# A change to a kernel

A Trainium2 kernel in raw Bass for eight cores. Each change is traced through the code before it is run; then its result is given, and at the end why.

## The inputs

From the reference program:

~~~python
kernel_name = 'mk_metaformer_d1_conv_nhwc512_r4_8652d1'
~~~

The reference program's inputs, by name, type and shape, before any split over the cores:

~~~text
x: float32 [32, 56, 56, 128]
L0_conv_w1: float32 [1, 1, 128, 64]
L0_conv_g1: float32 [64]
L0_conv_b1: float32 [64]
L0_conv_m1: float32 [64]
L0_conv_v1: float32 [64]
L0_conv_w2: float32 [3, 3, 2, 64]
L0_conv_g2: float32 [64]
L0_conv_b2: float32 [64]
L0_conv_m2: float32 [64]
L0_conv_v2: float32 [64]
L0_conv_w3: float32 [1, 1, 64, 128]
L0_conv_g3: float32 [128]
L0_conv_b3: float32 [128]
L0_conv_m3: float32 [128]
L0_conv_v3: float32 [128]
L0_ffn_Wa: float32 [3, 40, 40]
L0_ffn_ba: float32 [3, 40]
L0_ffn_Ws: float32 [3, 40, 40]
L0_ffn_bs: float32 [3, 40]
~~~

## The kernel

This version passes the check below. Parts that the changes do not touch are left out, as marked.

~~~python
from contextlib import ExitStack
import numpy as np
import concourse.bass as bass
from concourse import mybir
F32 = mybir.dt.float32
BF16 = mybir.dt.bfloat16
ALU = mybir.AluOpType
ACT = mybir.ActivationFunctionType
AX_X = mybir.AxisListType.X
P = 128
CORES = 8
BATCH_ALL, HEIGHT, WIDTH, C = 32, 56, 56, 128
BATCH = BATCH_ALL // CORES
CM = 64
HALF = CM // 2
PAIRS = BATCH // 2
NJ, NQ = 7, 8
NPAIR = (NJ + 1) // 2
NK, NO = 4, 2
RING = HEIGHT // (NK * NO)
GROUPS = PAIRS * RING
NT = NJ * P
NH = NT // NO
WPAD = 2
WROW = NJ * NQ * 2
WSLOT = WPAD + WROW
WLEN = RING * NK * WSLOT + 2 * WPAD
WIN_ROWS = (1, 2, 0, 3)
GE = 40
UNITS = 3
U0 = GE + 1
U1 = GE + 2
FW = 32
FB = UNITS * FW
NB = 3
NOUT = 6
YROWS = 32
YSTEP = 11
NIBBLE = 16
BN_EPS = 0.001
LN1_EPS, LN2_EPS = 1e-6, 1e-5
ROUND = float(2 ** 23)
BIG = float(2 ** 100)
F_NIB, F_HI, F_MID, F_LO, F_ONE, F_OFF = 0, 9, 15, 19, 21, 24
BEHIND = 5
ACT_TILES, ACT_FIRST, FIRST = 3, 2, 5
BASE_TILES, LAST_TILES, LAST = 1, 0, 4
LAST_FREE = 3
WARM = 6
KEEP_WARM = 5
STEPS = GROUPS + 12
FILLED, DRAINS = 6, 14
N_VAR = 1
N_LN = N_VAR + 4
N_RS = 3
N_FEAT = 17
F_READ = 5
N_POST = 10
K_ID, K_W16, K_IOTA, K_EPS, K_NHALF, K_PART = 0, 128, 176, 192, 206, 207
K_END = K_PART + 3
E_BN = K_END
E_W1 = E_BN + 4 * 4
EARLY = E_W1 + CM
L_V2 = 0
L_W3 = L_V2 + 2 * 3 * 2 * HALF
L_L0 = L_W3 + C
L_L1 = L_L0 + 2 * 2 * U0
L_L2 = L_L1 + 2 * UNITS * U1
LATE = L_L2 + (2 * NB - 1) * YROWS
def build(nc, x, early, late, out):
    ctx = ExitStack()
    with ctx:
        def sb(name, shape, dt=F32):
            return ctx.enter_context(nc.sbuf_tensor(name, shape, dt))
        def sem(name):
            return ctx.enter_context(nc.semaphore(name))
# ... lines 77 to 107 left out
        o_sb = sb("o_sb", [P, RING, NJ, C])
        feat = sb("feat", [P, RING, NB * FB], BF16)
        picks = sb("picks", [P, RING, NJ, 2])
        stats = sb("stats", [P, RING, 2, 2 * NPAIR, 3])
        rs_sb = sb("rs_sb", [P, RING, 4, 2 * NJ])
        std = sb("std", [P, 2 * NJ])
        inv = sb("inv", [P, 2 * NJ])
        half_sq = sb("half_sq", [P, 2 * NJ])
        near_one = sb("near_one", [P, 2 * NJ])
        veps = sb("veps", [P, RING, 2 * NJ])
        tvar = sb("tvar", [P, NJ])
        thr = sb("thr", [P, NJ])
        cen = sb("cen", [P, NJ, 2])
        yv = sb("yv", [P, NJ, 2])
        flags = sb("flags", [P, NJ, 64], BF16)
        hits = sb("hits", [P, NJ, 3 * NIBBLE], BF16)
        first_bf = sb("first_bf", [P, 3 * NIBBLE], BF16)
        best = sb("best", [P, NJ, 3])
        some = sb("some", [P, NJ, 3])
        rest = sb("rest", [P, NJ, 2])
        notadd = sb("notadd", [P, NJ])
        ft_sb = sb("ft_sb", [FB, 2, NB * P], BF16)
        h0_sb = sb("h0_sb", [UNITS * U0, 3, 4 * P])
        h1_sb = sb("h1_sb", [UNITS * U1, 5 * P])
        yt_sb = sb("yt_sb", [NB * YROWS, P])
        both = sb("both", [P, NJ, 3, 2])
        ysel = sb("ysel", [P, NJ, 3])
# ... lines 135 to 139 left out
        pt = ctx.enter_context(nc.psum_tensor("pt", [P, 1024], F32))
        p3 = ctx.enter_context(nc.psum_tensor("p3", [P, 1024], F32))
        p1 = ctx.enter_context(nc.psum_tensor("p1", [P, 512], F32))
        p2 = ctx.enter_context(nc.psum_tensor("p2", [P, 512], F32))
        ph0 = ctx.enter_context(nc.psum_tensor("ph0", [P, 512], F32))
        pm = ctx.enter_context(nc.psum_tensor("pm", [P, 512], F32))
        ph1 = pm
        pyt = p1[0:NB * YROWS, 0:P]
        py = pt[:, NT:NT + NB * YROWS]
# ... lines 149 to 156 left out
        setup_steps = sem("setup_steps")
# ... lines 158 to 161 left out
        std_ready = sem("std_ready")
        rs_steps = sem("rs_steps")
        z_ready = sem("z_ready")
        zt_psum = sem("zt_psum")
        zt_ready = sem("zt_ready")
        c1_psum = sem("c1_psum")
        win_ready = sem("win_ready")
        c2_psum = sem("c2_psum")
        h2_ready = sem("h2_ready")
        c3_psum = sem("c3_psum")
        x1_steps = sem("x1_steps")
        feat_steps = sem("feat_steps")
        ft_psum = sem("ft_psum")
        ft_ready = sem("ft_ready")
        h0_psum = sem("h0_psum")
        h0_ready = sem("h0_ready")
        h1_psum = sem("h1_psum")
        h1_ready = sem("h1_ready")
        yt_psum = sem("yt_psum")
        yt_ready = sem("yt_ready")
        y_psum = sem("y_psum")
        base_ready = sem("base_ready")
        base_act_ready = sem("base_act_ready")
        z_act_ready = sem("z_act_ready")
        post_steps = sem("post_steps")
        BN3_DIAG = 3
        CONV3_SETUP = BN3_DIAG + 1 + 2 * NO
        N_SETUP = CONV3_SETUP + 9 + UNITS + 2
        N_BN = 5
        N_CLEARED = 7
        BN_SCALE1, BN_SCALE2, BN_SCALE3 = 0, 2, 3
        def at(g, count, stage, *part):
            if 0 <= g < count:
                stage(g, *part)
        def base_tiles(g):
            return LAST_TILES if g >= GROUPS - LAST else BASE_TILES
        def act_tiles(g):
            return ACT_FIRST if 1 <= g < FIRST else ACT_TILES
        def feature_rows(g):
            return (p2 if g >= GROUPS - LAST_FREE else ph0)[0:FB, 0:NB * P // 2].bitcast(BF16)
        def layer0_bank(g, c):
            return p3[:, 512:1024] if c == 1 and g >= GROUPS - LAST_FREE else ph0
        with nc.Block() as block:
            @block.sync
            def _(sp):
                def load(g):
                    pair, v = divmod(g, RING)
                    if g >= RING:
                        sp.wait_ge(x1_steps, 2 * (g - RING + 1))
                    if g == 2:
                        sp.dma_start(late_sb[:], late).then_inc(late_loaded, 16)
                    sp.dma_start(x_sb[:, v].rearrange("p j c -> p (j c)"), x[g]).then_inc(x_loaded[v], 16)
                def copy_rows(g):
                    pair, v = divmod(g, RING)
                    sp.wait_ge(win_ready, 2 * g + 2)
                    k = NK * v
                    n = NK - 1 if v == RING - 1 else NK
                    sp.dma_start(win[CM:CM + HALF, :, WSLOT * (k + 1):WSLOT * (k + 1 + n)],
                                 win[HALF:CM, :, WSLOT * k:WSLOT * (k + n)]).then_inc(rows_copied[v], 16)
                    n = 1 if v == 0 else 0
                    sp.dma_start(win[CM + HALF:P, :, WSLOT * (k - 1 + n):WSLOT * (k + NK - 1)],
                                 win[0:HALF, :, WSLOT * (k + n):WSLOT * (k + NK)]).then_inc(rows_copied[v], 16)
                def store(g):
                    pair, v = divmod(g, RING)
                    sp.wait_ge(post_steps, N_POST * (g + 1))
                    sp.dma_start(out[g], o_sb[:, v].rearrange("p j c -> p (j c)")).then_inc(out_stored[v], 16)
                for step in range(STEPS):
                    if step < FILLED:
                        at(step, GROUPS, load)
                        at(step - 4, GROUPS, copy_rows)
                    elif step < DRAINS:
                        at(step, GROUPS, load)
                        at(step - 4, GROUPS, copy_rows)
                        at(step - 11, GROUPS, store)
                    else:
                        at(step - 4, GROUPS, copy_rows)
                        at(step - 11, GROUPS, store)
                for v in range(RING):
                    sp.wait_ge(out_stored[v], 16 * PAIRS)
            @block.tensor
            def _(pe):
                def warm_up(_):
                    for n in range(WARM):
                        nc.tensor.matmul(pm[:].rearrange("p (n c) -> p n c", c=P), ones[:], ones[:, None, :].to_broadcast([P, 4, P]),
                                         start=True, stop=True)
                def keep_warm(_):
                    nc.tensor.matmul(pm[:, 0:2 * P].rearrange("p (n c) -> p n c", c=P), ones[:], ones[:, None, :].to_broadcast([P, 2, P]),
                                     start=True, stop=True)
# ... lines 250 to 252 left out
                def spread_conv3(_):
                    pe.wait_ge(setup_steps, BN3_DIAG)
                    nc.tensor.matmul(p3[:, 0:2 * C], ones[:], diag[:], start=True, stop=True).then_inc(bn3_psum, 1)
                def transpose(g):
                    v = g % RING
                    pe.wait_ge(z_ready, g + 1)
                    pe.wait_ge(z_act_ready, g + 1)
                    if g >= 1:
                        pe.wait_ge(zt_ready, g)
                    shown = g - 8
                    if shown >= 0:
                        pe.wait_ge(post_steps, N_POST * shown + 1)
                    for j in range(NJ):
                        last = nc.tensor.transpose(pt[:, P * j:P * j + P], z_sb[:, v, j], ident)
                    last.then_inc(zt_psum, 1)
# ... lines 268 to 304 left out
                def conv3(g):
                    v = g % RING
                    pe.wait_ge(h2_ready, 2 * (g + 1))
                    if g == 0:
                        pe.wait_ge(setup_steps, CONV3_SETUP)
                    if g >= 1:
                        pe.wait_ge(x1_steps, 2 * g - 1)
                    for j in range(NJ):
                        for o in range(NO):
                            last = nc.tensor.matmul(p3[CM * o:CM * o + CM, P * j:P * j + P], h2_sb[:, j, o], w3_sb[:, o],
                                                    start=True, stop=True)
                    last.then_inc(c3_psum, 1)
                def features(g):
                    v = g % RING
                    pe.wait_ge(feat_steps, N_FEAT * (g + 1))
                    if g == 0:
                        pe.wait_ge(setup_steps, N_SETUP)
                    if g >= GROUPS - LAST_FREE:
                        pe.wait_ge(h2_ready, 2 * GROUPS)
                        pe.wait_ge(ft_ready, g)
                    elif g >= 1:
                        pe.wait_ge(h0_ready, 3 * g)
                    for b in range(NB):
                        last = nc.tensor.transpose(feature_rows(g)[:, P * b:P * b + P], feat[:, v, FB * b:FB * b + FB], ident_bf[:])
                    last.then_inc(ft_psum, 1)
                def cols(c):
                    return (0, 2 * P) if c < 2 else (2 * P, P)
                def layer0(g, c):
# ... lines 333 to 347 left out
                def layer1(g, c):
                    if c == 0 and g >= 1:
                        pe.wait_ge(h1_ready, 2 * g)
                    if c == 2:
                        pe.wait_ge(h1_ready, 2 * g + 1)
                    pe.wait_ge(h0_ready, 3 * g + c + 1)
                    lo, n = cols(c)
                    first = 2 * P if c == 1 else 0
                    for p in range(2):
                        last = nc.tensor.matmul(ph1[0:UNITS * U1, first:first + n], l1_sb[:, p], h0_sb[:, c, n * p:n * p + n],
                                                start=(p == 0), stop=(p == 1))
                    last.then_inc(h1_psum, 1)
# ... lines 360 to 372 left out
                def outputs(g):
                    v = g % RING
                    pe.wait_ge(yt_ready, g + 1)
                    if g >= 1:
                        pe.wait_ge(post_steps, N_POST * (g - 1) + 1)
                    t = min(g + 7, GROUPS - 1)
                    if t >= 0:
                        pe.wait_ge(zt_ready, t + 1)
                    nc.tensor.transpose(py, yt_sb[:], ident[0:NB * YROWS, 0:NB * YROWS]).then_inc(y_psum, 1)
# ... lines 382 to 425 left out
            def _(act):
                act.dma_start(early_sb[:], early).then_inc(early_loaded, 16)
                act.wait_ge(warm_ready, 1)
                nc.scalar.activation(warm[:], warm[:], ACT.Sqrt)
                def zt_out(g):
                    v = g % RING
                    act.wait_ge(zt_psum, g + 1)
                    if g >= RING:
                        act.wait_ge(c1_psum, g - RING + 1)
                    nc.scalar.copy(zt_sb[:, v].rearrange("p j t -> p (j t)"), pt[:, 0:NT]).then_inc(zt_ready, 1)
                def win_out(g, h):
                    v = g % RING
                    if h == 0:
                        act.wait_ge(c1_psum, g + 1)
                        if g == 0:
                            act.wait_ge(bn_folded, N_BN)
                            act.wait_ge(rings_cleared, N_CLEARED)
                        if g >= RING - 1:
                            act.wait_ge(c2_psum, g - RING + 2)
                    block = slice(CM * h, CM * h + CM)
                    dst = win[0:CM, h, WSLOT * NK * v:WSLOT * NK * (v + 1)].rearrange("p (k a) -> p k a", a=WSLOT)[:, :, WPAD:]
# ... lines 447 to 449 left out
                def h2_out(g):
                    v = g % RING
                    act.wait_ge(c2_psum, g + 1)
                    if g >= 1:
                        act.wait_ge(c3_psum, g)
                    for o in range(NO):
                        rows = slice(CM * o, CM * o + CM)
                        nc.scalar.activation(h2_sb[rows, :, o].rearrange("p j (a k) -> p j a k", k=NK),
                                             p2[rows, 0:NH].rearrange("p (k j a) -> p j a k", k=NK, j=NJ), ACT.Relu,
                                             scale=bn_scale[rows, BN_SCALE2:BN_SCALE2 + 1],
                                             bias=bn_bias[rows, BN_SCALE2:BN_SCALE2 + 1]).then_inc(h2_ready, 1)
                def normalise_act(g, part):
                    v = g % RING
                    if part == 0:
                        act.wait_ge(rs_steps, N_RS * (g + 1))
                        if g >= RING:
                            act.wait_ge(x1_steps, 2 * (g - RING + 1))
                    for j in range(1) if part == 0 else range(1, act_tiles(g)):
                        last = nc.scalar.activation(z_sb[:, v, j], x_sb[:, v, j], ACT.Identity,
                                                    scale=rs_sb[:, v, 0, j:j + 1], bias=rs_sb[:, v, 1, j:j + 1])
                    if part == 1:
                        last.then_inc(z_act_ready, 1)
                def base_act(g, part):
                    v = g % RING
                    w = (v + BEHIND) % RING
                    if part == 0:
                        act.wait_ge(rs_steps, N_RS * (g + BEHIND + 1))
                        act.wait_ge(feat_steps, N_FEAT * g + F_READ)
                    half = (base_tiles(g) + 1) // 2
                    for j in range(half) if part == 0 else range(half, base_tiles(g)):
                        nc.scalar.activation(o_sb[:, v, j], o_sb[:, v, j], ACT.Identity,
                                             scale=rs_sb[:, w, 2, NJ + j:NJ + j + 1],
                                             bias=rs_sb[:, w, 1, NJ + j:NJ + j + 1]).then_inc(base_act_ready, 1)
                def ft_out(g):
                    v = g % RING
                    act.wait_ge(ft_psum, g + 1)
                    if g >= 2:
                        act.wait_ge(h0_psum, 3 * (g - 1))
                    nc.scalar.copy(ft_sb[:, g % 2], feature_rows(g)).then_inc(ft_ready, 1)
                def h0_out(g, c):
                    v = g % RING
                    n = 4 * P if c < 2 else 2 * P
                    act.wait_ge(h0_psum, 3 * g + c + 1)
                    if g >= 1:
                        act.wait_ge(h1_psum, 3 * (g - 1) + c + 1)
                    nc.scalar.activation(h0_sb[:, c, 0:n], layer0_bank(g, c)[0:UNITS * U0, 0:n], ACT.Relu).then_inc(h0_ready, 1)
                def h1_out(g, part):
                    lo, n = ((0, 4 * P), (4 * P, P))[part]
                    act.wait_ge(h1_psum, 3 * g + 2 + part)
                    if g >= 1:
                        act.wait_ge(yt_psum, g)
                    nc.scalar.activation(h1_sb[:, lo:lo + n], ph1[0:UNITS * U1, 0:n], ACT.Relu).then_inc(h1_ready, 1)
                def yt_out(g):
                    v = g % RING
                    act.wait_ge(yt_psum, g + 1)
                    if g >= 1:
                        act.wait_ge(y_psum, g)
                    nc.scalar.copy(yt_sb[:], pyt).then_inc(yt_ready, 1)
                def roots(n):
                    w = n % RING
                    act.wait_ge(ln_steps, N_LN * n + N_VAR)
                    nc.scalar.activation(std[:], veps[:, w], ACT.Sqrt).then_inc(std_ready, 1)
                for step in range(STEPS):
# ... lines 513 to 555 left out
            def _(pool):
                nc.gpsimd.memset(ones[:], 1.0).then_inc(rings_cleared, 1)
                pads = win[:, :, WSLOT:-WSLOT - 2 * WPAD].rearrange("p h (k a) -> p h k a", a=WSLOT)[:, :, :, 0:WPAD]
                nc.gpsimd.memset(pads, 0.0).then_inc(rings_cleared, 1)
                nc.gpsimd.memset(win[:, :, 0:WSLOT], 0.0).then_inc(rings_cleared, 1)
                nc.gpsimd.memset(win[:, :, -WSLOT - 2 * WPAD:], 0.0).then_inc(rings_cleared, 1)
                nc.gpsimd.memset(feat[:], 0.0).then_inc(rings_cleared, 1)
                nc.gpsimd.memset(h2_sb[:], 0.0).then_inc(rings_cleared, 1)
                nc.gpsimd.memset(l0_sb[:], 0.0).then_inc(rings_cleared, 1)
                pool.wait_ge(early_loaded, 16)
                gain, shift, mean, var = (bn_sb[:, n] for n in range(4))
                nc.gpsimd.tensor_scalar(bn_tmp[:], var, 1.0, BN_EPS, ALU.mult, ALU.add).then_inc(bn_folded, 1)
                pool.wait_ge(bn_folded, 1)
                nc.gpsimd.tensor_tensor(bn_bias[:], bn_tmp[:], neg_half.to_broadcast([P, 4]), ALU.pow).then_inc(bn_folded, 1)
                pool.wait_ge(bn_folded, 2)
                nc.gpsimd.tensor_tensor(bn_scale[:], bn_bias[:], gain, ALU.mult).then_inc(bn_folded, 1)
                pool.wait_ge(bn_folded, 3)
                nc.gpsimd.tensor_tensor(bn_tmp[:], bn_scale[:], mean, ALU.mult).then_inc(bn_folded, 1)
                pool.wait_ge(bn_folded, 4)
                nc.gpsimd.tensor_tensor(bn_bias[:], shift, bn_tmp[:], ALU.subtract).then_inc(bn_folded, 1)
                def scales(n):
                    w = n % RING
                    pool.wait_ge(ln_steps, N_LN * (n + 1))
                    nc.gpsimd.tensor_scalar(rs_sb[:, w, 3].rearrange("p (n j) -> p n j", n=2), stats[:, w, :, 0:NJ, 1], -1.0, 1.0,
                                            ALU.mult, ALU.mult).then_inc(rs_steps, 1)
                    nc.gpsimd.tensor_scalar(rs_sb[:, w, 2], rs_sb[:, w, 0], 1.0, 1.0, ALU.mult, ALU.add).then_inc(rs_steps, 1)
                    pool.wait_ge(rs_steps, N_RS * n + 1)
                    nc.gpsimd.tensor_tensor(rs_sb[:, w, 1], rs_sb[:, w, 0], rs_sb[:, w, 3], ALU.mult).then_inc(rs_steps, 1)
                def base_pool(g, part):
                    v = g % RING
                    w = (v + BEHIND) % RING
                    if part == 0:
                        pool.wait_ge(rs_steps, N_RS * (g + BEHIND + 1))
                        pool.wait_ge(feat_steps, N_FEAT * g + F_READ)
                    first = base_tiles(g)
                    half = (first + NJ) // 2
                    for j in range(first, half) if part == 0 else range(half, NJ):
                        last = nc.gpsimd.tensor_scalar(o_sb[:, v, j], o_sb[:, v, j], rs_sb[:, w, 2, NJ + j:NJ + j + 1],
                                                       rs_sb[:, w, 1, NJ + j:NJ + j + 1], ALU.mult, ALU.add)
                    if part == 1:
                        last.then_inc(base_ready, 1)
                def normalise(g):
                    v = g % RING
                    pool.wait_ge(rs_steps, N_RS * (g + 1))
                    if g >= RING:
                        pool.wait_ge(x1_steps, 2 * (g - RING + 1))
                    pool.nop(nofuse=True)
                    for j in range(act_tiles(g), NJ):
                        last = nc.gpsimd.tensor_scalar(z_sb[:, v, j], x_sb[:, v, j], rs_sb[:, v, 0, j:j + 1],
                                                       rs_sb[:, v, 1, j:j + 1], ALU.mult, ALU.add)
                    last.then_inc(z_ready, 1)
                for step in range(STEPS):
                    if step < FILLED:
                        at(step, GROUPS + BEHIND, scales)
                        at(step, GROUPS, normalise)
                    elif step < DRAINS:
                        at(step - 8, GROUPS, base_pool, 1)
                        at(step, GROUPS + BEHIND, scales)
                        at(step, GROUPS, normalise)
                        at(step - 7, GROUPS, base_pool, 0)
                    else:
                        at(step - 8, GROUPS, base_pool, 1)
                        at(step, GROUPS + BEHIND, scales)
                        at(step - 7, GROUPS, base_pool, 0)
            @block.vector
            def _(dve):
                nc.vector.memset(warm[:], 1.0).then_inc(warm_ready, 1)
                nc.vector.memset(stats[:], 0.0).then_inc(setup_steps, 1)
                dve.wait_ge(setup_steps, 1)
                def fold_conv3(_):
                    dve.wait_ge(bn_folded, N_BN)
                    nc.vector.tensor_scalar(diag[:, 0:C], ident, bn_scale[:, BN_SCALE3:BN_SCALE3 + 1], None, ALU.mult).then_inc(setup_steps, 1)
                    nc.vector.tensor_scalar(diag[:, C:2 * C], ident, bn_bias[:, BN_SCALE3:BN_SCALE3 + 1], None, ALU.mult).then_inc(setup_steps, 1)
                def split_conv3(_):
                    k = BN3_DIAG
                    dve.wait_ge(late_loaded, 16)
                    dve.wait_ge(rings_cleared, N_CLEARED)
                    dve.wait_ge(bn3_psum, 1)
                    nc.vector.tensor_tensor(w3_sb[:], w3_raw[:, None, :].to_broadcast([P, NO, C]),
                                            p3[:, None, 0:C].to_broadcast([P, NO, C]), ALU.mult).then_inc(setup_steps, 1)
                    dve.wait_ge(setup_steps, k + 1)
                    for o in range(NO):
                        row = CM * (1 - o)
                        nc.vector.tensor_copy(w3_sb[row:row + 1, o], p3[row:row + 1, C:2 * C]).then_inc(setup_steps, 1)
                        nc.vector.memset(h2_sb[row:row + 1, :, o], 1.0).then_inc(setup_steps, 1)
                def split_layer0(_):
                    k = CONV3_SETUP
                    nc.vector.tensor_copy(ident_bf[:], ident).then_inc(setup_steps, 1)
                    nc.vector.tensor_copy(first_bf[:], first_hit).then_inc(setup_steps, 1)
                    dve.wait_ge(rings_cleared, N_CLEARED)
                    ones_cols = feat[:].rearrange("p v (t f) -> p v t f", f=FW)[:, :, 0:NJ, F_ONE:F_ONE + 3]
                    for v in range(RING):
                        last = nc.vector.memset(ones_cols[:, v], 1.0)
                    last.then_inc(setup_steps, 1)
                    part, wide, src = l0_part, l0_rest, l0_raw
                    pick = [kc[0:FB, K_PART + n:K_PART + n + 1] for n in range(3)]
                    nc.vector.tensor_copy(part[:, 0], src).then_inc(setup_steps, 1)
                    dve.wait_ge(setup_steps, k + 4)
                    nc.vector.tensor_tensor(wide[:], src, part[:, 0], ALU.subtract).then_inc(setup_steps, 1)
                    dve.wait_ge(setup_steps, k + 5)
                    nc.vector.tensor_copy(part[:, 1], wide[:]).then_inc(setup_steps, 1)
                    dve.wait_ge(setup_steps, k + 6)
                    nc.vector.tensor_tensor(part[:, 2], wide[:], part[:, 1], ALU.subtract).then_inc(setup_steps, 1)
                    dve.wait_ge(setup_steps, k + 7)
                    nc.vector.tensor_scalar(wide[:], part[:, 0], pick[0], None, ALU.mult).then_inc(setup_steps, 1)
                    dve.wait_ge(setup_steps, k + 8)
                    nc.vector.scalar_tensor_tensor(wide[:], part[:, 1], pick[1], wide[:], ALU.mult, ALU.add).then_inc(setup_steps, 1)
                    dve.wait_ge(setup_steps, k + 9)
                    to = [(FW * t, l0_sb[FW * t:FW * t + FW, 0:2, :, U0 * t:U0 * t + U0].rearrange("p a s n -> p (a s) n"), 0, 4) for t in range(UNITS)]
                    to += [(0, l0_sb[0:FW, 2, :, U0 * a:U0 * a + U0], 2 * a, 2) for a in range(2)]
                    for row, dst, first, n in to:
                        rows, cols = slice(row, row + FW), slice(U0 * first, U0 * (first + n))
                        nc.vector.scalar_tensor_tensor(dst, part[rows, 2, cols].rearrange("p (s n) -> p s n", n=U0), pick[2][rows],
                                                       wide[rows, cols].rearrange("p (s n) -> p s n", n=U0),
                                                       ALU.mult, ALU.add).then_inc(setup_steps, 1)
                def pair_of(tiles, i):
                    if 2 * i + 1 < NJ:
                        return tiles[:, 2 * i:2 * i + 2].rearrange("p t c -> p c t")
                    return tiles[:, 2 * i, :, None].to_broadcast([P, C, 2])
                def stats1(g, i):
                    pair, v = divmod(g, RING)
                    if i == 0:
                        dve.wait_ge(x_loaded[v], 16 * (pair + 1))
                    last = nc.vector.bn_stats(stats[:, v, 0, 2 * i:2 * i + 2].rearrange("p t s -> p (t s)"), pair_of(x_sb[:, v], i))
                    if i == NPAIR - 1:
                        last.then_inc(stats1_taken, 1)
                def stats2(g, i):
                    v = g % RING
                    if i == 0:
                        dve.wait_ge(x1_steps, 2 * (g + 1))
                    last = nc.vector.bn_stats(stats[:, (v + BEHIND) % RING, 1, 2 * i:2 * i + 2].rearrange("p t s -> p (t s)"),
                                              pair_of(o_sb[:, v], i))
                    if i == NPAIR - 1:
                        last.then_inc(stats2_taken, 1)
                def moments(n):
                    w = n % RING
                    if n == 0:
                        dve.wait_ge(early_loaded, 16)
                    dve.wait_ge(stats1_taken, min(n, GROUPS - 1) + 1)
                    if n >= BEHIND:
                        dve.wait_ge(stats2_taken, n - BEHIND + 1)
                    if n >= RING:
                        dve.wait_ge(z_ready, n - RING + 1)
                        dve.wait_ge(z_act_ready, n - RING + 1)
                    nc.vector.scalar_tensor_tensor(veps[:, w].rearrange("p (n j) -> p n j", n=2), stats[:, w, :, 0:NJ, 2], 1.0 / C,
                                                   eps.rearrange("p (n j) -> p n j", n=2), ALU.mult, ALU.add).then_inc(ln_steps, 1)
                def inverse(n, part):
                    w = n % RING
# ... lines 704 to 707 left out
                    elif part == 1:
                        dve.wait_ge(ln_steps, k + 1)
                        nc.vector.scalar_tensor_tensor(half_sq[:], inv[:], -0.5, inv[:], ALU.mult, ALU.mult).then_inc(ln_steps, 1)
                    elif part == 2:
                        dve.wait_ge(ln_steps, k + 2)
                        nc.vector.tensor_tensor(near_one[:], half_sq[:], veps[:, w], ALU.mult).then_inc(ln_steps, 1)
                    else:
                        dve.wait_ge(ln_steps, k + 3)
                        old = n - RING - BEHIND
                        if old >= 0:
                            dve.wait_ge(base_ready, old + 1)
                            dve.wait_ge(base_act_ready, sum(base_tiles(n) for n in range(old + 1)))
                        nc.vector.scalar_tensor_tensor(rs_sb[:, w, 0], near_one[:], 1.5, inv[:], ALU.add, ALU.mult).then_inc(ln_steps, 1)
                def residual(g, part):
                    pair, v = divmod(g, RING)
                    z = z_sb[:, v].rearrange("p j c -> p (j c)")
                    if part == 0:
                        dve.wait_ge(c3_psum, g + 1)
                        nc.vector.tensor_tensor(z, p3[:, 0:NT], z, ALU.add).then_inc(x1_steps, 1)
                    else:
                        dve.wait_ge(x1_steps, 2 * g + 1)
                        if g >= RING:
                            dve.wait_ge(out_stored[v], 16 * pair)
                        nc.vector.scalar_tensor_tensor(o_sb[:, v].rearrange("p j c -> p (j c)"), z, 0.0, x_sb[:, v].rearrange("p j c -> p (j c)"),
                                                       ALU.max, ALU.add).then_inc(x1_steps, 1)
                def features(g, part):
                    v = g % RING
                    w = (v + BEHIND) % RING
                    k = N_FEAT * g
                    f = feat[:, v].rearrange("p (t f) -> p t f", f=FW)[:, 0:NJ]
                    m = picks[:, v]
                    def spread(ap, n):
                        return ap[:, :, :, None].to_broadcast([P, NJ, ap.shape[2], n])
                    def each(ap, n):
                        return ap[:, :, None].to_broadcast([P, NJ, n])
                    if part == 0:
                        dve.wait_ge(ln_steps, N_LN * (g + BEHIND + 1))
                        nc.vector.tensor_tensor(tvar[:], veps[:, w, NJ:], rs_sb[:, w, 0, NJ:], ALU.mult).then_inc(feat_steps, 1)
                        dve.wait_ge(rs_steps, N_RS * (g + BEHIND + 1))
                        nc.vector.tensor_tensor(cen[:], o_sb[:, v, :, 45:47], each(rs_sb[:, w, 3, NJ:], 2), ALU.add).then_inc(feat_steps, 1)
                    elif part == 1:
                        dve.wait_ge(feat_steps, k + 1)
                        nc.vector.scalar_tensor_tensor(thr[:], tvar[:], 0.5, stats[:, w, 1, 0:NJ, 1], ALU.mult, ALU.add).then_inc(feat_steps, 1)
                        dve.wait_ge(feat_steps, k + 2)
                        nc.vector.tensor_tensor(yv[:], cen[:], each(rs_sb[:, w, 0, NJ:], 2), ALU.mult).then_inc(feat_steps, 1)
                    elif part == 2:
                        dve.wait_ge(feat_steps, k + 3)
                        nc.vector.scalar_tensor_tensor(flags[:], o_sb[:, v, :, 0:64], 1.0, each(thr[:], 64),
                                                       ALU.mult, ALU.is_gt).then_inc(feat_steps, 1)
                        dve.wait_ge(feat_steps, k + 4)
                        if g >= RING:
                            dve.wait_ge(ft_psum, g - RING + 1)
                        nc.vector.tensor_copy(f[:, :, F_HI:F_MID].rearrange("p t (a n) -> p t a n", n=3), spread(yv[:], 3)).then_inc(feat_steps, 1)
                    elif part == 3:
                        if g == 0:
                            dve.wait_ge(setup_steps, N_SETUP)
                        dve.wait_ge(feat_steps, k + 5)
                        nc.vector.tensor_tensor(hits[:], flags[:, :, NIBBLE:64], first_bf[:, None, :].to_broadcast([P, NJ, 3 * NIBBLE]),
                                                ALU.mult).then_inc(feat_steps, 1)
                        dve.wait_ge(feat_steps, k + 6)
                        nc.vector.tensor_tensor(rest[:], yv[:], f[:, :, F_HI:F_MID:3], ALU.subtract).then_inc(feat_steps, 1)
                        if g >= RING:
                            dve.wait_ge(post_steps, N_POST * (g - RING + 1))
                        nc.vector.tensor_tensor(m[:, :, 0], flags[:, :, 0], flags[:, :, 1], ALU.mult).then_inc(feat_steps, 1)
                    elif part == 4:
                        dve.wait_ge(feat_steps, k + 7)
                        nc.vector.tensor_reduce(best[:], hits[:].rearrange("p t (a n) -> p t a n", n=NIBBLE), AX_X, ALU.min).then_inc(feat_steps, 1)
                        dve.wait_ge(feat_steps, k + 8)
                        nc.vector.tensor_copy(f[:, :, F_MID:F_LO].rearrange("p t (a n) -> p t a n", n=2), spread(rest[:], 2)).then_inc(feat_steps, 1)
                        dve.wait_ge(feat_steps, k + 9)
                        nc.vector.tensor_tensor(notadd[:], flags[:, :, 0], m[:, :, 0], ALU.subtract).then_inc(feat_steps, 1)
                    elif part == 5:
                        dve.wait_ge(feat_steps, k + 10)
                        nc.vector.tensor_scalar(some[:], best[:], 0.0, None, ALU.is_lt).then_inc(feat_steps, 1)
                        dve.wait_ge(feat_steps, k + 11)
                        nc.vector.tensor_tensor(f[:, :, F_LO:F_ONE], rest[:], f[:, :, F_MID:F_LO:2], ALU.subtract).then_inc(feat_steps, 1)
                        dve.wait_ge(feat_steps, k + 12)
                        nc.vector.tensor_tensor(m[:, :, 1], notadd[:], flags[:, :, 2], ALU.mult).then_inc(feat_steps, 1)
                    else:
                        dve.wait_ge(feat_steps, k + 13)
                        nc.vector.scalar_tensor_tensor(f[:, :, F_NIB:F_HI].rearrange("p t (a n) -> p t a n", n=3), spread(best[:], 3), float(NIBBLE),
                                                       spread(some[:], 3), ALU.add, ALU.mult).then_inc(feat_steps, 1)
                        dve.wait_ge(feat_steps, k + 15)
                        nc.vector.tensor_scalar(f[:, :, F_OFF:F_OFF + 2], m, -1.0, 1.0, ALU.mult, ALU.add).then_inc(feat_steps, 1)
                def post(g, part):
                    v = g % RING
                    k = N_POST * g
                    m = picks[:, v]
                    if part == 0:
                        dve.wait_ge(y_psum, g + 1)
                        nc.vector.tensor_tensor(both[:], py[:, 0:NJ * YSTEP].rearrange("p (t n) -> p t n", n=YSTEP)[:, :, 0:NOUT].rearrange("p t (a s) -> p t a s", s=2),
                                                      m[:, :, None, :].to_broadcast([P, NJ, 3, 2]), ALU.mult).then_inc(post_steps, 1)
                        nc.vector.tensor_tensor(active[:], m[:, :, 0], m[:, :, 1], ALU.add).then_inc(post_steps, 1)
                    elif part == 1:
                        dve.wait_ge(post_steps, k + 1)
                        nc.vector.tensor_tensor(ysel[:], both[:, :, :, 0], both[:, :, :, 1], ALU.add).then_inc(post_steps, 1)
                    elif part == 2:
                        dve.wait_ge(post_steps, k + 3)
                        nc.vector.tensor_scalar(yclip[:], ysel[:], 0.0, float(NIBBLE - 1), ALU.max, ALU.min).then_inc(post_steps, 1)
                    elif part == 3:
                        dve.wait_ge(post_steps, k + 4)
                        nc.vector.tensor_scalar(yround[:], yclip[:, :, 0:2], ROUND, ROUND, ALU.add, ALU.subtract).then_inc(post_steps, 1)
                    elif part == 4:
                        dve.wait_ge(post_steps, k + 5)
                        nc.vector.scalar_tensor_tensor(target[:], yround[:], 1.0, active[:, :, None].to_broadcast([P, NJ, 2]),
                                                             ALU.add, ALU.mult).then_inc(post_steps, 1)
                    elif part == 5:
                        dve.wait_ge(post_steps, k + 6)
                        nc.vector.tensor_tensor(hot[:], iota1[:, None, None, :].to_broadcast([P, NJ, 2, NIBBLE]),
                                                      target[:, :, :, None].to_broadcast([P, NJ, 2, NIBBLE]), ALU.is_equal).then_inc(post_steps, 1)
                    elif part in (6, 7):
                        n, lo = ((0, 32), (1, 36))[part - 6]
                        dve.wait_ge(post_steps, k + part + 1)
                        if part == 6:
                            dve.wait_ge(base_ready, g + 1)
                            dve.wait_ge(base_act_ready, sum(base_tiles(n) for n in range(g + 1)))
                        o = o_sb[:, v, :, lo:lo + NIBBLE]
                        nc.vector.scalar_tensor_tensor(o, hot[:, :, n], 2.0, o, ALU.mult, ALU.add).then_inc(post_steps, 1)
                    else:
                        dve.wait_ge(post_steps, k + 9)
                        o = o_sb[:, v, :, 40]
                        nc.vector.scalar_tensor_tensor(o, yclip[:, :, 2], 0.5, o, ALU.is_gt, ALU.add).then_inc(post_steps, 1)
                for step in range(STEPS):
                    if step < FILLED:
# ... lines 832 to 909 left out
def _constants():
    k = np.zeros((P, K_END), np.float32)
    k[:, K_ID:K_ID + P] = np.eye(P)
    k[:, K_W16:K_W16 + 48] = np.tile(np.arange(-16, 0), 3)
    k[:, K_IOTA:K_IOTA + 16] = np.arange(1, 17)
    k[:, K_EPS:K_EPS + NJ] = LN1_EPS
    k[:, K_EPS + NJ:K_EPS + 2 * NJ] = LN2_EPS
    k[:, K_NHALF] = -0.5
    for row, part in _feature_parts():
        for t in range(UNITS):
            k[FW * t + row, K_PART + part] = 1.0
    return k
def _feature_parts():
    rows = [(F_NIB + 3 * a + n, n) for a in range(3) for n in range(3)]
    rows += [(F_HI + 3 * a + n, n) for a in range(2) for n in range(3)]
    rows += [(F_MID + 2 * a + n, n) for a in range(2) for n in range(2)]
    rows += [(F_LO + a, 0) for a in range(2)]
    rows += [(F_ONE + n, n) for n in range(3)]
    rows += [(F_OFF + a, 0) for a in range(2)]
    return rows
# ... lines 930 to 947 left out
def _place(inputs):
# ... lines 949 to 951 left out
    for n, part in enumerate("gbmv"):
        p1, p2, p3 = f[part + "1"], f[part + "2"], f[part + "3"]
        bn[:, n, 0] = np.tile(p1[:HALF], 4)
        bn[:, n, 1] = np.tile(p1[HALF:], 4)
        bn[:, n, 2] = np.tile(p2, 2)
# ... lines 957 to 965 left out
    l0 = np.tile(_layer0(W, bias).transpose(2, 0, 1, 3), (UNITS, 1, 1, 1))
# ... lines 967 to 973 left out
        def head(t, m, row, which):
            l2[t, :GE, m, row] = W[p][2][which]
            l2[t, GE + p, m, row] = bias[p][2][which]
# ... lines 977 to 990 left out
    for first, part in ((0, _constants()), (E_BN, bn), (E_W1, f["w1"].reshape(C, CM))):
        early[:, first:first + part.size // P] = part.reshape(P, -1)
    w3 = np.tile(f["w3"].reshape(CM, C), (NO, 1))
    for first, rows, part in ((L_V2, P, v2), (L_W3, P, w3), (L_L0, FB, l0), (L_L1, UNITS * U0, l1), (L_L2, UNITS * U1, l2)):
        late[:rows, first:first + part.size // rows] = part.reshape(rows, -1)
    return {"early": early, "late": late}
IMAGE_DIMS = (PAIRS, 2, RING, NK, NO, NJ, NQ, C)
GROUP_ORDER = (0, 2, 4, 6, 1, 3, 5, 7)
def _to_groups(images):
    return np.ascontiguousarray(images.reshape(IMAGE_DIMS).transpose(GROUP_ORDER)).reshape(GROUPS, P, NT)
def _from_groups(groups):
    dims = [IMAGE_DIMS[d] for d in GROUP_ORDER]
    return groups.reshape(dims).transpose(np.argsort(GROUP_ORDER)).reshape(BATCH, HEIGHT, WIDTH, C)
def kernel(**inputs):
    import concourse.bacc as bacc
    from concourse.bass_utils import run_bass_kernel_spmd as run
    nc = bacc.Bacc("TRN2", target_bir_lowering=False, num_devices=CORES)
    weights = {f"{n}_dram": a for n, a in _place({n: a for n, a in inputs.items() if n != "x"}).items()}
    x = np.asarray(inputs["x"]).reshape(CORES, BATCH, HEIGHT, WIDTH, C)
    per_core = [{"x_dram": _to_groups(x[core]), **weights} for core in range(CORES)]
    args = [nc.dram_tensor(n, a.shape, mybir.dt.from_np(a.dtype), kind="ExternalInput").ap() for n, a in per_core[0].items()]
    args.append(nc.dram_tensor("out_dram", (GROUPS, P, NT), F32, kind="ExternalOutput").ap())
    build(nc, *args)
    results = run(nc, per_core, core_ids=list(range(CORES))).results
    return np.concatenate([_from_groups(r["out_dram"]) for r in results], axis=0)
~~~

## The check

Each version is built for the chip and then run in the instruction-level simulator with its race detector on. The run must end, and the outputs must be finite and agree with the reference within bounds. A version can fail by a data race, a semaphore race, a deadlock, NaN or inf, wrong values, a read of memory that it has not written, or a refusal by the build. The simulator fills memory that was never written with NaN and refuses most reads of bytes that still belong to an earlier tile. The race detector takes semaphore waits and drains, with what follows from them, as order. Queue order serves between TensorE's matmuls and transposes, except in the row-tile case below; on another engine it does not order a compute instruction's write after an earlier compute instruction's read, whatever the distance. It also counts as data races, when nothing orders them, two engines on one PSUM bank and 32-partition quadrant, reads included; two matmuls from different row tiles of one tiling mode into one bank and quadrant; and two Pool instructions in which different Q7 cores both read or both write the same 16 partitions, the cores being counted from each operand's start partition. A wait on an engine's compute instruction covers its earlier compute instructions. Most reads of SBUF or PSUM bytes last written under another tensor's name are refused, padding included.

## Change 1, to the kernel above

~~~diff
--- before.py
+++ after.py
@@ -46,6 +46,7 @@
 ACT_TILES, ACT_FIRST, FIRST = 3, 2, 5
 BASE_TILES, LAST_TILES, LAST = 1, 0, 4
 LAST_FREE = 3
+FLAG_RING = 2
 WARM = 6
 KEEP_WARM = 5
 STEPS = GROUPS + 12
@@ -53,8 +54,9 @@
 N_VAR = 1
 N_LN = N_VAR + 4
 N_RS = 3
-N_FEAT = 17
-F_READ = 5
+N_FEAT = 7
+F_FLAGS = 3
+N_SPARE = 10
 N_POST = 10
 K_ID, K_W16, K_IOTA, K_EPS, K_NHALF, K_PART = 0, 128, 176, 192, 206, 207
 K_END = K_PART + 3
@@ -119,7 +121,7 @@
         thr = sb("thr", [P, NJ])
         cen = sb("cen", [P, NJ, 2])
         yv = sb("yv", [P, NJ, 2])
-        flags = sb("flags", [P, NJ, 64], BF16)
+        flags = sb("flags", [P, FLAG_RING, NJ, 64], BF16)
         hits = sb("hits", [P, NJ, 3 * NIBBLE], BF16)
         first_bf = sb("first_bf", [P, 3 * NIBBLE], BF16)
         best = sb("best", [P, NJ, 3])
@@ -171,6 +173,7 @@
         c3_psum = sem("c3_psum")
         x1_steps = sem("x1_steps")
         feat_steps = sem("feat_steps")
+        spare_steps = sem("spare_steps")
         ft_psum = sem("ft_psum")
         ft_ready = sem("ft_ready")
         h0_psum = sem("h0_psum")
@@ -317,6 +320,7 @@
                 def features(g):
                     v = g % RING
                     pe.wait_ge(feat_steps, N_FEAT * (g + 1))
+                    pe.wait_ge(spare_steps, N_SPARE * (g + 1))
                     if g == 0:
                         pe.wait_ge(setup_steps, N_SETUP)
                     if g >= GROUPS - LAST_FREE:
@@ -474,7 +478,8 @@
                     w = (v + BEHIND) % RING
                     if part == 0:
                         act.wait_ge(rs_steps, N_RS * (g + BEHIND + 1))
-                        act.wait_ge(feat_steps, N_FEAT * g + F_READ)
+                        act.wait_ge(feat_steps, N_FEAT * g + F_FLAGS)
+                        act.wait_ge(spare_steps, N_SPARE * g + 1)
                     half = (base_tiles(g) + 1) // 2
                     for j in range(half) if part == 0 else range(half, base_tiles(g)):
                         nc.scalar.activation(o_sb[:, v, j], o_sb[:, v, j], ACT.Identity,
@@ -586,7 +591,8 @@
                     w = (v + BEHIND) % RING
                     if part == 0:
                         pool.wait_ge(rs_steps, N_RS * (g + BEHIND + 1))
-                        pool.wait_ge(feat_steps, N_FEAT * g + F_READ)
+                        pool.wait_ge(feat_steps, N_FEAT * g + F_FLAGS)
+                        pool.wait_ge(spare_steps, N_SPARE * g + 1)
                     first = base_tiles(g)
                     half = (first + NJ) // 2
                     for j in range(first, half) if part == 0 else range(half, NJ):
@@ -594,6 +600,45 @@
                                                        rs_sb[:, w, 1, NJ + j:NJ + j + 1], ALU.mult, ALU.add)
                     if part == 1:
                         last.then_inc(base_ready, 1)
+                def spares(g, part):
+                    v = g % RING
+                    w = (v + BEHIND) % RING
+                    k = N_SPARE * g
+                    f = feat[:, v].rearrange("p (t f) -> p t f", f=FW)[:, 0:NJ]
+                    m = picks[:, v]
+                    flag = flags[:, g % FLAG_RING]
+                    def spread(ap, n):
+                        return ap[:, :, :, None].to_broadcast([P, NJ, ap.shape[2], n])
+                    def each(ap, n):
+                        return ap[:, :, None].to_broadcast([P, NJ, n])
+                    if part == 0:
+                        pool.wait_ge(rs_steps, N_RS * (g + BEHIND + 1))
+                        nc.gpsimd.tensor_tensor(cen[:], o_sb[:, v, :, 45:47], each(rs_sb[:, w, 3, NJ:], 2), ALU.add).then_inc(spare_steps, 1)
+                        pool.wait_ge(spare_steps, k + 1)
+                        nc.gpsimd.tensor_tensor(yv[:], cen[:], each(rs_sb[:, w, 0, NJ:], 2), ALU.mult).then_inc(spare_steps, 1)
+                        pool.wait_ge(spare_steps, k + 2)
+                        if g >= RING:
+                            pool.wait_ge(ft_psum, g - RING + 1)
+                        if g == 0:
+                            pool.wait_ge(setup_steps, N_SETUP)
+                        nc.gpsimd.tensor_copy(f[:, :, F_HI:F_MID].rearrange("p t (a n) -> p t a n", n=3), spread(yv[:], 3)).then_inc(spare_steps, 1)
+                        pool.wait_ge(spare_steps, k + 3)
+                        nc.gpsimd.tensor_tensor(rest[:], yv[:], f[:, :, F_HI:F_MID:3], ALU.subtract).then_inc(spare_steps, 1)
+                        pool.wait_ge(spare_steps, k + 4)
+                        nc.gpsimd.tensor_copy(f[:, :, F_MID:F_LO].rearrange("p t (a n) -> p t a n", n=2), spread(rest[:], 2)).then_inc(spare_steps, 1)
+                        pool.wait_ge(spare_steps, k + 5)
+                        nc.gpsimd.tensor_tensor(f[:, :, F_LO:F_ONE], rest[:], f[:, :, F_MID:F_LO:2], ALU.subtract).then_inc(spare_steps, 1)
+                    else:
+                        pool.wait_ge(feat_steps, N_FEAT * g + F_FLAGS)
+                        if g >= RING:
+                            pool.wait_ge(post_steps, N_POST * (g - RING + 1))
+                        nc.gpsimd.tensor_tensor(m[:, :, 0], flag[:, :, 0], flag[:, :, 1], ALU.mult).then_inc(spare_steps, 1)
+                        pool.wait_ge(spare_steps, k + 7)
+                        nc.gpsimd.tensor_tensor(notadd[:], flag[:, :, 0], m[:, :, 0], ALU.subtract).then_inc(spare_steps, 1)
+                        pool.wait_ge(spare_steps, k + 8)
+                        nc.gpsimd.tensor_tensor(m[:, :, 1], notadd[:], flag[:, :, 2], ALU.mult).then_inc(spare_steps, 1)
+                        pool.wait_ge(spare_steps, k + 9)
+                        nc.gpsimd.tensor_scalar(f[:, :, F_OFF:F_OFF + 2], m, -1.0, 1.0, ALU.mult, ALU.add).then_inc(spare_steps, 1)
                 def normalise(g):
                     v = g % RING
                     pool.wait_ge(rs_steps, N_RS * (g + 1))
@@ -608,15 +653,20 @@
                     if step < FILLED:
                         at(step, GROUPS + BEHIND, scales)
                         at(step, GROUPS, normalise)
+                        at(step - 5, GROUPS, spares, 0)
                     elif step < DRAINS:
-                        at(step - 8, GROUPS, base_pool, 1)
                         at(step, GROUPS + BEHIND, scales)
                         at(step, GROUPS, normalise)
+                        at(step - 6, GROUPS, spares, 1)
+                        at(step - 5, GROUPS, spares, 0)
                         at(step - 7, GROUPS, base_pool, 0)
+                        at(step - 7, GROUPS, base_pool, 1)
                     else:
-                        at(step - 8, GROUPS, base_pool, 1)
                         at(step, GROUPS + BEHIND, scales)
+                        at(step - 6, GROUPS, spares, 1)
+                        at(step - 5, GROUPS, spares, 0)
                         at(step - 7, GROUPS, base_pool, 0)
+                        at(step - 7, GROUPS, base_pool, 1)
             @block.vector
             def _(dve):
                 nc.vector.memset(warm[:], 1.0).then_inc(warm_ready, 1)
@@ -735,7 +785,6 @@
                     w = (v + BEHIND) % RING
                     k = N_FEAT * g
                     f = feat[:, v].rearrange("p (t f) -> p t f", f=FW)[:, 0:NJ]
-                    m = picks[:, v]
                     def spread(ap, n):
                         return ap[:, :, :, None].to_broadcast([P, NJ, ap.shape[2], n])
                     def each(ap, n):
@@ -743,52 +792,33 @@
                     if part == 0:
                         dve.wait_ge(ln_steps, N_LN * (g + BEHIND + 1))
                         nc.vector.tensor_tensor(tvar[:], veps[:, w, NJ:], rs_sb[:, w, 0, NJ:], ALU.mult).then_inc(feat_steps, 1)
-                        dve.wait_ge(rs_steps, N_RS * (g + BEHIND + 1))
-                        nc.vector.tensor_tensor(cen[:], o_sb[:, v, :, 45:47], each(rs_sb[:, w, 3, NJ:], 2), ALU.add).then_inc(feat_steps, 1)
                     elif part == 1:
                         dve.wait_ge(feat_steps, k + 1)
                         nc.vector.scalar_tensor_tensor(thr[:], tvar[:], 0.5, stats[:, w, 1, 0:NJ, 1], ALU.mult, ALU.add).then_inc(feat_steps, 1)
+                    elif part == 2:
+                        if g >= FLAG_RING:
+                            dve.wait_ge(spare_steps, N_SPARE * (g - FLAG_RING + 1))
                         dve.wait_ge(feat_steps, k + 2)
-                        nc.vector.tensor_tensor(yv[:], cen[:], each(rs_sb[:, w, 0, NJ:], 2), ALU.mult).then_inc(feat_steps, 1)
-                    elif part == 2:
-                        dve.wait_ge(feat_steps, k + 3)
-                        nc.vector.scalar_tensor_tensor(flags[:], o_sb[:, v, :, 0:64], 1.0, each(thr[:], 64),
+                        nc.vector.scalar_tensor_tensor(flags[:, g % FLAG_RING], o_sb[:, v, :, 0:64], 1.0, each(thr[:], 64),
                                                        ALU.mult, ALU.is_gt).then_inc(feat_steps, 1)
-                        dve.wait_ge(feat_steps, k + 4)
-                        if g >= RING:
-                            dve.wait_ge(ft_psum, g - RING + 1)
-                        nc.vector.tensor_copy(f[:, :, F_HI:F_MID].rearrange("p t (a n) -> p t a n", n=3), spread(yv[:], 3)).then_inc(feat_steps, 1)
                     elif part == 3:
                         if g == 0:
                             dve.wait_ge(setup_steps, N_SETUP)
+                        dve.wait_ge(feat_steps, k + 3)
+                        nc.vector.tensor_tensor(hits[:], flags[:, g % FLAG_RING, :, NIBBLE:64], first_bf[:, None, :].to_broadcast([P, NJ, 3 * NIBBLE]),
+                                                ALU.mult).then_inc(feat_steps, 1)
+                    elif part == 4:
+                        dve.wait_ge(feat_steps, k + 4)
+                        nc.vector.tensor_reduce(best[:], hits[:].rearrange("p t (a n) -> p t a n", n=NIBBLE), AX_X, ALU.min).then_inc(feat_steps, 1)
+                    elif part == 5:
                         dve.wait_ge(feat_steps, k + 5)
-                        nc.vector.tensor_tensor(hits[:], flags[:, :, NIBBLE:64], first_bf[:, None, :].to_broadcast([P, NJ, 3 * NIBBLE]),
-                                                ALU.mult).then_inc(feat_steps, 1)
+                        nc.vector.tensor_scalar(some[:], best[:], 0.0, None, ALU.is_lt).then_inc(feat_steps, 1)
+                    else:
+                        if g >= RING:
+                            dve.wait_ge(ft_psum, g - RING + 1)
                         dve.wait_ge(feat_steps, k + 6)
-                        nc.vector.tensor_tensor(rest[:], yv[:], f[:, :, F_HI:F_MID:3], ALU.subtract).then_inc(feat_steps, 1)
-                        if g >= RING:
-                            dve.wait_ge(post_steps, N_POST * (g - RING + 1))
-                        nc.vector.tensor_tensor(m[:, :, 0], flags[:, :, 0], flags[:, :, 1], ALU.mult).then_inc(feat_steps, 1)
-                    elif part == 4:
-                        dve.wait_ge(feat_steps, k + 7)
-                        nc.vector.tensor_reduce(best[:], hits[:].rearrange("p t (a n) -> p t a n", n=NIBBLE), AX_X, ALU.min).then_inc(feat_steps, 1)
-                        dve.wait_ge(feat_steps, k + 8)
-                        nc.vector.tensor_copy(f[:, :, F_MID:F_LO].rearrange("p t (a n) -> p t a n", n=2), spread(rest[:], 2)).then_inc(feat_steps, 1)
-                        dve.wait_ge(feat_steps, k + 9)
-                        nc.vector.tensor_tensor(notadd[:], flags[:, :, 0], m[:, :, 0], ALU.subtract).then_inc(feat_steps, 1)
-                    elif part == 5:
-                        dve.wait_ge(feat_steps, k + 10)
-                        nc.vector.tensor_scalar(some[:], best[:], 0.0, None, ALU.is_lt).then_inc(feat_steps, 1)
-                        dve.wait_ge(feat_steps, k + 11)
-                        nc.vector.tensor_tensor(f[:, :, F_LO:F_ONE], rest[:], f[:, :, F_MID:F_LO:2], ALU.subtract).then_inc(feat_steps, 1)
-                        dve.wait_ge(feat_steps, k + 12)
-                        nc.vector.tensor_tensor(m[:, :, 1], notadd[:], flags[:, :, 2], ALU.mult).then_inc(feat_steps, 1)
-                    else:
-                        dve.wait_ge(feat_steps, k + 13)
                         nc.vector.scalar_tensor_tensor(f[:, :, F_NIB:F_HI].rearrange("p t (a n) -> p t a n", n=3), spread(best[:], 3), float(NIBBLE),
                                                        spread(some[:], 3), ALU.add, ALU.mult).then_inc(feat_steps, 1)
-                        dve.wait_ge(feat_steps, k + 15)
-                        nc.vector.tensor_scalar(f[:, :, F_OFF:F_OFF + 2], m, -1.0, 1.0, ALU.mult, ALU.add).then_inc(feat_steps, 1)
                 def post(g, part):
                     v = g % RING
                     k = N_POST * g
~~~

### Trace

1. The diff, in order.
- Constants: `FLAG_RING = 2`; `N_FEAT` 17 to 7; `F_READ = 5` replaced by `F_FLAGS = 3`; `N_SPARE = 10`.
- `flags` becomes `[P, 2, NJ, 64]` BF16, which is 896 bytes more per partition. New semaphore `spare_steps`.
- PE `features` adds a wait for `spare_steps` 10(g+1).
- `base_act` and `base_pool` wait for `feat_steps` 7g+3 and `spare_steps` 10g+1.
- New Pool stage `spares(g, 0/1)` touches `cen`, `yv`, `rest`, `notadd`, `picks`, and `feat` columns F_HI to F_ONE and F_OFF.
- Pool schedule: `spares` inserted, and `base_pool(.,1)` moves from step g+8 to step g+7.
- DVE `features` loses ten instructions and their waits, and gains a `spare_steps` wait.

2. Counts. HEIGHT 56 gives RING = 7; PAIRS = 2, GROUPS = 14, STEPS = 26. DVE increments per group are tvar 1, thr 2, flags 3, hits 4, best 5, some 6, nibble 7, which equals `N_FEAT`. Pool increments are cen 1, yv 2, hi 3, rest 4, mid 5, lo 6, m0 7, notadd 8, m1 9, off 10, which equals `N_SPARE`. Each semaphore is incremented by one engine only. `spares(0,0)` runs at step 5, `spares(0,1)` at step 6 before `spares(1,0)`, and `spares(13,1)` at step 19. Per-group increments therefore stay contiguous, and no wait can be met by a foreign increment.

3. Pool read-after-write. Each consumer follows its producer's count: yv waits k+1, hi k+2, rest k+3, mid k+4, lo k+5, notadd k+7, m1 k+8, off k+9. The race detector takes semaphore waits and drains as order, so these waits matter. All are present, and every operand starts at partition 0.

4. Pool write-after-read on the single buffers. Does cen(g+1) overwrite bytes still being read by yv(g)? The wait k+2 precedes it. For `yv`, readers hi and rest are covered by k+4. For `rest`, the last reader is lo at k+6; `spares(g,1)` waits k+7 before `spares(g+1,0)`, which covers it. For `notadd`, reader m1 is covered by k+9. The off instruction's read of `m` is covered by the next group's 10(g+1)+1.

5. First reads. `cen` reads `o_sb[v]` and `rs_sb[w,3]`. The wait `rs_steps >= 3(g+6)` follows scales(g+5), which itself waited `ln_steps` 5(g+6). DVE reaches that after `stats2_taken` g+1, hence after `x1_steps` 2(g+1). The same chain covers `rs_sb[w,0]`. The memset of `feat` and the ones columns precede Pool's writes through `setup_steps >= N_SETUP` at g = 0.

6. Flag slots. flags(2) rewrites slot 0: the wait is `spare_steps` 10, so the Pool readers of group 0 are done. hits(0), the DVE reader, is the fourth increment of group 0, and the wait k+2 = 16 covers it. At g = 13 the wait is 120, which is groups 0 to 11. Slot (g mod 2) is used by hits and by Pool alike.

7. `feat` and `picks` reuse. Pool waits `ft_psum` g-6 before rewriting `feat[v]`, and DVE waits the same before the nibble columns; the columns are disjoint. `m` is rewritten after `post_steps` 10(g-6), which covers both post readers of group g-7. PE's transpose waits both 7(g+1) and 10(g+1). `post(g,0)` reads `m` after `y_psum` g+1, which PE posts after that wait.

8. In-place base. `base_pool` and `base_act` overwrite `o_sb[v]`; readers are stats2 and flags on DVE (both covered by 7g+3) and cen (10g+1), all waited on. Moving part 1 to step g+7 leaves it after part 0, on disjoint tiles, and it carries no wait. `inverse(n,3)` overwrites `rs_sb[w,0]` after `base_ready` n-11; that `base_pool` follows `spares(n-12,0)` on Pool, so yv's read is covered too.

9. The removed DVE wait on `rs_steps` 3(g+6). It may also have protected `stats[...,1]`, which scales reads on Pool. Does `stats1(7)` now race with scales(0)? It waits for load(7), which waits `x1_steps` 2; residual(0) waits `c3_psum` 1, which follows transpose(0) and so `z_ready` 1; normalise(0) follows `rs_steps` 3. It is ordered. For the second half, `stats2(g+7)` follows residual(g+7), hence normalise(g+7), later on Pool than scales(g+5). For n = 4 the next writer is stats2(6), after normalise(6). Closed.

10. DVE single buffers with the new counts: tvar is read by thr (k+2), thr by flags (k+3), hits by best (k+5), and `best`/`some` by nibble (k+7). The next group's first wait 7(g+1)+1 covers the last.

11. Deadlock. DVE flags(g) waits for `spares(g-2,1)` at Pool step g+4. That needs scales(g+4), flags(g-2) and post(g-9), all before flags(g), since DVE already needs inverse(g+5) for features(g,0). The `post_steps` and `ft_psum` waits now on Pool formerly sat on DVE inside the same group's features, ahead of the same consumers.

12. One newer dependence: PE features(g) needs `spares(g,1)`, which sits behind scales(g+6). That needs stats2(g+1), and so conv3(g+1) on PE. The PE order is left out. A printed line helps: features(11) waits `h2_ready` 28, and h2_out(13) waits `c3_psum` 13, so conv3(12) precedes features(11) in a passing order. The ACT analogue, ft_out(g) against roots(g+6), rests on left-out lines, and no printed line shows a cycle. Pool's `setup_steps` wait at step 5 needs split_layer0, which must precede features(0,3) on DVE. Normalise 0 to 5 are already issued by then.

13. Legality. The moved instructions use only SBUF, with add, subtract, mult and copies of at most four dimensions. No PSUM operand reaches Pool. Values go through the same fp32 arithmetic and BF16 outputs. Growth of 896 bytes is small.

14. Weighing. No unordered pair, wrong count or stale read appears. The riskiest new access is the two-slot `flags` read on Pool, closed by `dve.wait_ge(spare_steps, N_SPARE * (g - FLAG_RING + 1))`. The remaining risk is a cycle through the left-out ACT or PE order, at scales(g+6) ahead of `spares(g,1)`. The forecast is a pass.

Verdict before the run: it passes the check (chance of passing: 77 in 100).

### Result

The version passed the check.

## Why change 1 passed

A near version deadlocked:

~~~text
DeadlockException: Deadlock detected!
simulate(): machine quiescent with 33 timeline(s) still parked — deadlock:
  core 0 I-1466: parked on SemWait { wait: SyncWait { sync_type: semaphore, id: 144, ant_name: Some("ft_psum"), wait_mode: sem_ge_imm, wait_value: Some(1), wait_reg: None }, receive_overhead_ns: 8 }
  core 0 I-2067: parked on SemWait { wait: SyncWait { sync_type: semaphore, id: 143, ant_name: Some("spare_steps"), wait_mode: sem_ge_imm, wait_value: Some(11), wait_reg: None }, receive_overhead_ns: 35 }
[cut]
~~~

From that version to this one:

~~~diff
--- before.py
+++ after.py
@@ -654,15 +654,16 @@
                         at(step, GROUPS + BEHIND, scales)
                         at(step, GROUPS, normalise)
+                        at(step - 5, GROUPS, spares, 0)
                     elif step < DRAINS:
                         at(step, GROUPS + BEHIND, scales)
                         at(step, GROUPS, normalise)
+                        at(step - 6, GROUPS, spares, 1)
                         at(step - 5, GROUPS, spares, 0)
-                        at(step - 6, GROUPS, spares, 1)
                         at(step - 7, GROUPS, base_pool, 0)
                         at(step - 7, GROUPS, base_pool, 1)
                     else:
                         at(step, GROUPS + BEHIND, scales)
+                        at(step - 6, GROUPS, spares, 1)
                         at(step - 5, GROUPS, spares, 0)
-                        at(step - 6, GROUPS, spares, 1)
                         at(step - 7, GROUPS, base_pool, 0)
                         at(step - 7, GROUPS, base_pool, 1)
~~~

The place most easily broken is the order of `spares` on Pool. Pool waits on counts that its own instructions produce, so `spare_steps` must rise group by group: six counts from part 0, then four from part 1, before the next group begins. Three placements keep this: `at(step - 5, GROUPS, spares, 0)` in the `step < FILLED` branch, which issues `spares(0, 0)` at step 5, and `at(step - 6, GROUPS, spares, 1)` ahead of `at(step - 5, GROUPS, spares, 0)` in the `step < DRAINS` branch and again in the last one.

The near version lacked the first, so `spares(0, 0)` was never issued, and at step 6 it put `spares(1, 0)` before `spares(0, 1)`. Its first instruction brings the count to 1; then `pool.wait_ge(spare_steps, k + 1)` asks for 11 (k = 10). The four counts of `spares(0, 1)` lie behind that wait. This matches I-2067, parked at `spare_steps` 11. PE's `features(0)` needs 10, so `ft_psum` never reaches 1; I-1466 is likely `ft_out(0)` on ACT. The message names neither engine.

Either fault alone would park Pool by the code's counts: with `spares(0, 0)` but the swapped order, the count would be 7 (not run). The deciding rule is the code's: a wait cannot be met by increments issued behind it on the same engine.

On a chip. No chip run of this version is shown, and a pass in the simulator leaves that open.

The trace in hindsight. The forecast was right. Step 2 decided it: it placed `spares(0,0)` at step 5 and `spares(0,1)` at step 6 before `spares(1,0)`, the two facts the near version lacked. It used them against foreign increments, not against Pool blocking itself, and step 14 named the two-slot `flags` read as the riskiest access instead.

Steps 11 and 12 looked for a cycle across engines; step 12 rested partly on the left-out PE and ACT order. The pass settles that doubt in the simulator: `scales(g+6)` ahead of `spares(g,1)` closes no cycle.

To carry over. When work moves to an engine that waits on its own running counter, list the stage calls for the first steps of every schedule branch: check that group 0's first part is issued and that each group's counts are finished before the next group's first wait.
